# A change to a kernel

A Trainium2 kernel in raw Bass. Each change is traced through the code before it is run; then its result is given, and at the end why.

## The inputs

The reference program's inputs, by name, type and shape:

~~~text
x: float32 [16, 128, 256]
fside_S2_0: float32 [128]
ctx_2048: float32 [16, 128, 256]
L0_attn_W_Q: float32 [16, 256, 128]
L0_attn_b_Q: float32 [16, 128]
L0_attn_W_K: float32 [16, 256, 128]
L0_attn_b_K: float32 [16, 128]
L0_attn_W_V: float32 [16, 256, 128]
L0_attn_b_V: float32 [16, 128]
L0_attn_W_O: float32 [16, 128, 256]
L0_attn_b_O: float32 [256]
L0_xattn_k: float32 [16, 256]
L0_ffn_gate_w: float32 [16, 256]
L0_ffn_expert_gate_up: float32 [16, 352, 256]
L0_ffn_expert_down: float32 [16, 256, 176]
L0_ffn_shared_gate_up: float32 [1408, 256]
L0_ffn_shared_down: float32 [256, 704]
L0_ffn_shared_gate_vec: float32 [1, 256]
~~~

## The kernel

This version passes the check below. Parts that the changes do not touch are left out, as marked.

~~~python
import numpy as np
import concourse.bass as bass
from concourse import mybir
from contextlib import ExitStack
F32 = mybir.dt.float32
F32R = mybir.dt.float32r
ALU = mybir.AluOpType
ACT = mybir.ActivationFunctionType
AX = mybir.AxisListType
BATCH, SEQ, D = 16, 128, 256
HEADS, DH = 16, 128
PAIRS = HEADS // 2
GB = 4
GROUPS = BATCH // GB
GT = GB * SEQ
CH = D // 128
# ... lines 17 to 23 left out
W_USES = [W_AT.count(i) for i in range(WRING)]
W_NTH = [W_AT[:p].count(W_AT[p]) for p in range(PAIRS)]
W_BEFORE = [max(q for q in range(p + PAIRS) if W_AT[q % PAIRS] == W_AT[p]) for p in range(PAIRS)]
RANKS = 8
FILTERS = SEQ // RANKS
EXPERTS, TOPK, INTER, SHARED = 16, 4, 176, 704
IREST = INTER - 128
SBLK = 2 * SHARED // 128
SCH = (SHARED + 127) // 128
SLAST = SHARED - 128 * (SCH - 1)
LG = EXPERTS + 2
TOKENS = BATCH * SEQ
SLOTS = (TOKENS * TOPK + EXPERTS * 127) // 128
FILL = 7 * 4 * 128
ROWS = -(-(EXPERTS * TOKENS + SLOTS * 128) // FILL) * FILL
# ... lines 39 to 45 stand in the diff
TURNS = ((0, True), (1, True), (2, True), (0, False), (3, True), (1, False))
TURN_AT = (2, 2, 0, 1, 0, 1)
TURN_OF = {True: (0, 1, 2, 4), False: (3, 5)}
# ... lines 49 to 61 stand in the diff
    w_dram = nc.dram_tensor("w_dram", (PAIRS, 2, 128, CH, PW), F32, kind="Internal").ap()
    with ExitStack() as ctx:
        def sb(name, shape, dt=F32, c=ctx):
            return c.enter_context(nc.sbuf_tensor(name, shape, dt))
        def bank(name):
            return ctx.enter_context(nc.psum_tensor(name, [128, 512], F32))
        def sem(name):
            return ctx.enter_context(nc.semaphore(name))
        banks = [bank(f"bank{i}") for i in range(8)]
        x = sb("x", [128, BATCH, D])
        ident = sb("ident", [128, 128])
        stats = sb("stats", [128, BATCH, 6])
# ... lines 74 to 81 left out
        count = sb("count", [128, 2, 128], BF16)
        route = sb("route", [128, 3 * EXPERTS + 2 + BATCH + 1])
        iota = route[:, 0:EXPERTS]
        ebase = route[:, EXPERTS:2 * EXPERTS]
        tiles128 = route[:, 2 * EXPERTS:3 * EXPERTS]
        slot_n = route[:, 3 * EXPERTS:3 * EXPERTS + 1]
        slot_row = route[:, 3 * EXPERTS + 1:3 * EXPERTS + 2]
        at = 3 * EXPERTS + 2
        token_id = route[:, at:at + BATCH]
        spare_id = route[:, at + BATCH:at + BATCH + 1]
# ... lines 92 to 94 left out
        found = sb("found", [128, SLOTS])
        token_at = sb("token_at", [128, SLOTS], U32)
# ... lines 97 to 114 left out
        before = sb("before", [128, EXPERTS])
# ... lines 116 to 123 left out
        xhat = sb("xhat", [128, GB, D], c=tctx)
# ... lines 125 to 133 left out
        wo = sb("wo", [128, HEADS, D], c=tctx)
        bqk = sb("bqk", [128, PAIRS, 4], c=tctx)
        bv = sb("bv", [128, HEADS], c=tctx)
        bo = sb("bo", [128, D], c=tctx)
# ... lines 138 to 141 left out
        zeros = sb("zeros", [128, 4, XW], c=tctx)
# ... lines 143 to 151 left out
        ctxg = sb("ctxg", [128, GB, D], c=xctx)
        xn = sb("xn", [128, GB, D], c=xctx)
        vcs = sb("vcs", [128, GB, D], c=xctx)
# ... lines 155 to 162 left out
        toep = sb("toep", [128, FILTERS, D], c=xctx)
# ... lines 164 to 166 left out
        xctx.close()
        ectx = ExitStack()
        gctx = ExitStack()
        gus_raw = sb("gus_raw", [128, CH, SBLK * 128], c=gctx)
        gctx.close()
        gus_lo = sb("gus_lo", [128, CH, SBLK * 128], F32R, ectx)
        gus_hi = sb("gus_hi", [128, CH, SBLK * 128], F32R, ectx)
        dns = sb("dns", [128, SCH, D], c=ectx)
        sg = [sb(f"sg{i}", [128, GT], c=ectx) for i in range(2)]
        hs = [sb(f"hs{i}", [128, GT], c=ectx) for i in range(2)]
        th = [sb("th0", [128, CH, GT], F32R, ectx)]
        tl = [sb("tl0", [128, CH, GT], F32R, ectx)]
# ... lines 179 to 185 stand in the diff
        gctx = ExitStack()
        xe_all = sb("xe_all", [128, 4, XW], c=gctx)
        xe = [xe_all[:, i, :] for i in range(4)]
        gctx.close()
        xh = sb("xh", [128, GB, XW], c=ectx)
        gctx = ExitStack()
        xe_hi = [sb(f"xe_hi{i}", [128, CH, 128], F32R, gctx) for i in range(2)]
        xe_lo = [sb(f"xe_lo{i}", [128, CH, 128], F32R, gctx) for i in range(2)]
        gctx.close()
        again = sb("again", [128, GB, D], c=ectx)
        gctx = ExitStack()
        gue_raw = sb("gue_raw", [128, EXPERTS, CH, 2 * INTER], c=gctx)
        gctx.close()
        gctx = ExitStack()
        ys = [sb(f"ys{j}", [128, SUMS, GB, D], c=gctx) for j in range(GROUPS)]
# ... lines 201 to 207 stand in the diff
        small_loaded = sem("small_loaded")
        wo_loaded = sem("wo_loaded")
        raw_loaded = [sem(f"raw_loaded{i}") for i in range(2)]
        w_stored = [sem(f"w_stored{i}") for i in range(WRING)]
        w_loaded = [sem(f"w_loaded{i}") for i in range(WRING)]
        w_hi_done = sem("w_hi_done")
        w_lo_done = sem("w_lo_done")
        stats_done = sem("stats_done")
        var_ready = sem("var_ready")
        rstd_ready = sem("rstd_ready")
        newton_done = sem("newton_done")
        xhat_ready = sem("xhat_ready")
# ... lines 220 to 261 left out
        down_loaded = sem("down_loaded")
# ... lines 263 to 272 left out
        tt_ready = sem("tt_ready")
# ... lines 274 to 294 left out
        gate_ready = sem("gate_ready")
        upb_ready = sem("upb_ready")
        sg_done = sem("sg_done")
        hm_done = sem("hm_done")
        hm_used = sem("hm_used")
        acc_added = sem("acc_added")
        et_ready = sem("et_ready")
        eh_hi_done = sem("eh_hi_done")
        eh_lo_done = sem("eh_lo_done")
        eup_ready = sem("eup_ready")
        es_done = sem("es_done")
# ... lines 306 to 311 stand in the diff
        stored = sem("stored")
        scattered = [sem(f"scattered{g}") for g in range(GROUPS)]
        xe_loaded = [sem(f"xe_loaded{i}") for i in range(4)]
        y_stored = [sem(f"y_stored{i}") for i in range(SUMS)]
        diag_ready, spread, spread_taken, matched, id_ready = [sem(n) for n in ("diag_ready", "spread", "spread_taken", "matched", "id_ready")]
        ys_loaded = [[sem(f"ys_loaded{i}_{j}") for j in range(GROUPS)] for i in range(SUMS)]
        sums_zero = sem("sums_zero")
        block = ctx.enter_context(nc.Block())
        def attention(step):
            for g in range(GROUPS):
                for p in range(PAIRS):
# ... lines 323 to 326 left out
        def _(sp):
# ... lines 328 to 334 left out
            def fill(n):
                rows = rows_dram[n * FILL:(n + 1) * FILL, :].rearrange("(n p r) d -> p n r d", p=128, r=4)
                sp.dma_start(rows, zeros[:].unsqueeze(1).to_broadcast([128, FILL // 512, 4, XW])).then_inc(zero_filled, 16)
            n = 0
            for p in range(PAIRS):
# ... lines 340 to 355 left out
                if p == 1:
                    sp.dma_start(skip[:], skip_in).then_inc(skip_loaded, 16)
                    sp.dma_start(same[:], same_in).then_inc(skip_loaded, 16)
                    sp.dma_start(toep[:], toep_in).then_inc(conv_loaded, 16)
                    sp.dma_start(ctxg[:], ctx_in[:, 0:GB, :]).then_inc(ctx_loaded, 16)
                    sp.dma_start(c_t[:], ctxt_in[0]).then_inc(ctxt_loaded, 16)
                    sp.dma_start(gate[:], gate_in).then_inc(consts_loaded, 16)
                    sp.dma_start(count[:], count_in).then_inc(consts_loaded, 16)
                    sp.dma_start(route[:], route_in).then_inc(consts_loaded, 16)
# ... lines 365 to 371 left out
            for g in range(1, GROUPS):
                for p in range(PAIRS):
# ... lines 374 to 377 left out
                    if g > 1 and p == 3:
                        sp.wait_ge(y_taken, FILTERS * (g - 1))
                        sp.dma_start(c_t[:], ctxt_in[g - 1]).then_inc(ctxt_loaded, 16)
# ... lines 381 to 384 left out
                    if g == 2 and p < SUMS:
                        rows = sums_dram[p].rearrange("(n p) d -> p n d", p=128)
                        sp.dma_start(rows, zeros[:, 0, 0:D].unsqueeze(1).to_broadcast([128, TOKENS // 128 + 1, D])).then_inc(sums_zero, 16)
                    if p == 5:
                        sp.wait_ge(skip_taken, 2 * g)
                        sp.dma_start(ctxg[:], ctx_in[:, g * GB:(g + 1) * GB, :]).then_inc(ctx_loaded, 16)
            sp.wait_ge(v_ready, 2 * PAIRS * GROUPS)
            sp.wait_ge(y_taken, FILTERS * (GROUPS - 1))
            sp.dma_start(c_t[:], ctxt_in[GROUPS - 1]).then_inc(ctxt_loaded, 16)
            sp.dma_start(gus_raw[:], gus_in).then_inc(gus_loaded, 16)
            sp.dma_start(dns[:], downs_in).then_inc(down_loaded, 16)
            sp.wait_ge(acc_taken, 2 * GROUPS)
            for part in range(4):
# ... lines 398 to 406 stand in the diff
            def slot_rows(s):
                return bass.ds(sp.value_load(table[1:2, s:s + 1], min_val=0, max_val=ROWS - 128), 128)
            def slot_load(s):
                sp.dma_start(xe[s % 4][:], rows_dram[slot_rows(s), :]).then_inc(xe_loaded[s % 4], 16)
            for s in range(4):
                slot_load(s)
            for s in range(SLOTS - 4):
                sp.wait_ge(et_ready, s + 1)
                sp.wait_ge(id_ready, s + 1)
                slot_load(s + 4)
            for i in LAST_SUMS:
                sp.wait_ge(y_stored[i], 16 * len(range(i, SLOTS, SUMS)))
# ... lines 419 to 431 left out
        def _(pe):
# ... lines 433 to 442 left out
            def token_turn(n):
                g, routed = TURNS[n]
# ... lines 445 to 448 left out
                for c in range(CH):
                    for b in range(GB):
                        src = xh[:, b, c * 128:(c + 1) * 128] if routed else again[:, b, c * 128:(c + 1) * 128]
                        last = nc.tensor.transpose(banks[c][:, b * 128:(b + 1) * 128], src, ident[:])
                    last.then_inc(tt_ready, 1)
            def token_logits(g, o):
# ... lines 455 to 459 left out
                for b in range(GB):
                    t = slice(b * 128, (b + 1) * 128)
# ... lines 462 to 465 left out
            def token_ranks(g, bank):
# ... lines 467 to 470 left out
                nc.tensor.matmul(o, count[:, 0, :], chosen[:].rearrange("p b e -> p (b e)"),
                                 start=True, stop=False)
                last = nc.tensor.matmul(o, count[:, 1, :],
                                        run[:, GB * g:GB * (g + 1), :].rearrange("p b e -> p (b e)"),
                                        start=False, stop=True)
                if g == GROUPS - 1:
                    last = nc.tensor.matmul(bank[:, 128:128 + EXPERTS], count[:, 1, :], run[:, BATCH, :],
# ... lines 478 to 592 left out
            def step(g, p, live, first):
# ... lines 594 to 616 left out
                if live(3):
# ... lines 618 to 624 left out
                    for b in range(GB):
                        for h in range(2):
                            last = nc.tensor.matmul(
                                acc[b // 2][:, (b % 2) * D:(b % 2 + 1) * D], z_t[h][:, b, :],
# ... lines 629 to 633 left out
                for h in range(2):
# ... lines 635 to 640 left out
                    if live(1):
# ... lines 642 to 646 left out
                        for b in range(GB):
                            t = slice(b * SEQ, (b + 1) * SEQ)
# ... lines 649 to 680 left out
                    pe.wait_ge(zt_taken, s * 2 - 2)
                    token_logits(g - 2, zt_bank)
                if p == 1 and g == GROUPS:
                    pe.wait_ge(back_added, 2 * (GROUPS - 1))
                    token_turn(2)
            attention(step)
            def shared_block(blk, o, q):
                f = slice(blk * 128, (blk + 1) * 128)
                return product3_at(o[:], [(gus_hi[:, c, f], gus_lo[:, c, f], th[q][:, c, :], tl[q][:, c, :])
                                       for c in range(CH)])
            def shared_up(k, i, gates=True, ups=True):
                n, q = k * SCH + i, SHARED_AT[k]
# ... lines 693 to 698 stand in the diff
                    pe.wait_ge(gus_lo_done, 1)
                    pe.wait_ge(s_taken, 2 * PAIRS * GROUPS)
                    pe.wait_ge(zt_taken, 2 * PAIRS * GROUPS)
                if i == 0:
                    pe.wait_ge(tl_done, CH * ((2, 3, 5, 4)[k] + 1))
                if n > 1:
                    pe.wait_ge(sg_done, n - 1)
                    if i == 1:
                        pe.wait_ge(hm_done, n - 1)
                if k == GROUPS - 1 and i < 2:
                    pe.wait_ge(eh_done, SLOTS - 1 + i)
# ... lines 710 to 715 stand in the diff
                    shared_block(SCH - 1 + i, banks[4 + at], q).then_inc(upb_ready, 1)
            def shared_down(k, i):
                n = k * SCH + i
                pe.wait_ge(hm_done, n + 1)
                if n == 0:
                    pe.wait_ge(down_loaded, 16)
                    pe.wait_ge(acc_taken, 2 * GROUPS)
                if i == 0 and k:
                    pe.wait_ge(acc_added, GB * k)
                if i == 0 and k == GROUPS - 1:
                    pe.wait_ge(ey_taken, SLOTS)
                for b in range(GB):
                    last = nc.tensor.matmul(banks[6 + b // 2][:, (b % 2) * D:(b % 2 + 1) * D],
                                            hs[n % 2][:, b * 128:(b + 1) * 128], dns[:, i, :],
                                            start=(i == 0 and b % 2 == 0), stop=(i == SCH - 1), skip_group_check=True)
# ... lines 731 to 738 left out
                last.then_inc(et_ready, 1)
            def slot_up(s, e):
                pe.wait_ge(eh_lo_done, s + 1)
                if s >= 2:
                    pe.wait_ge(eh_done, s - 1)
                product3(banks[2 + s % 2][:, 0:2 * INTER],
                         [(xe_hi[s % 2][:, c, :], xe_lo[s % 2][:, c, :],
                           gue_hi[:, e, c, :].rearrange("p a n -> p (a n)"),
                           gue_lo[:, e, c, :].rearrange("p a n -> p (a n)"))
                          for c in range(CH)]).then_inc(eup_ready, 1)
            def slot_turn(s):
# ... lines 750 to 755 stand in the diff
            def slot_down(s, e):
                pe.wait_ge(eht_taken, s + 1)
                if s >= 2:
                    pe.wait_ge(ey_taken, s - 1)
# ... lines 760 to 769 stand in the diff
                shared_up(k, i)
                n = k * SCH + i - 1
                if n >= 0 and not (k == 2 and i == 0) and not (k == 3 and i == 0):
                    shared_down(n // SCH, n % SCH)
            def conv(lo, hi, skipped=None):
                for f in range(lo, hi):
                    if f == skipped:
                        continue
                    if f > 1:
                        pe.wait_ge(y_taken, FILTERS * (GROUPS - 1) + f - 1)
                    cross_conv(GROUPS - 1, f, banks[f % 2])
# ... lines 781 to 821 left out
            shared_down(1, SCH - 1)
# ... lines 823 to 826 left out
            nc.tensor.transpose(banks[1][0:2, 256:384], slot[:], ident[:]).then_inc(slot_turned, 1)
            pe.wait_ge(diag_ready, 1)
            nc.tensor.matmul(banks[1][:, 384:512], count[:, 1, :], diag[:], start=True, stop=True,
                             skip_group_check=True).then_inc(spread, 1)
            for i in range(3, SCH):
                unit(2, i)
            pe.wait_ge(table_ready, 1)
            pe.wait_ge(spread_taken, 1)
            slot_transpose(0)
            slot_transpose(1)
            shared_down(2, SCH - 1)
# ... lines 838 to 843 stand in the diff
                    slot_up(s, experts[s % 4])
                if s + 1 < SLOTS:
                    experts[(s + 1) % 4] = slot_expert(s + 1)
                if s + 2 < SLOTS:
                    slot_transpose(s + 2)
                if s >= 2:
                    slot_down(s - 2, experts[(s - 2) % 4])
                if s == SLOTS:
                    shared_up(GROUPS - 1, 0, ups=False)
                if 1 <= s <= SLOTS:
                    slot_turn(s - 1)
                if s == SLOTS:
                    shared_up(GROUPS - 1, 0, gates=False)
            for i in range(1, SCH):
                unit(GROUPS - 1, i)
            shared_down(GROUPS - 1, SCH - 1)
        @block.scalar
        def _(act):
            def split_hi(n):
# ... lines 863 to 867 left out
                nc.scalar.copy(w_hi[:, W_AT[p], n % CH, :], raw[n % 2][:]).then_inc(w_hi_done, 1)
            def route_exp(g):
                bs = slice(g * GB, (g + 1) * GB)
# ... lines 871 to 878 left out
            def take_turned(dst, h, ready, taken):
                for c in range(CH):
                    act.wait_ge(ready, 2 * h + c + 1)
                    nc.scalar.copy(dst[:, c * GB:(c + 1) * GB, :],
                                   banks[c][:].rearrange("p (b t) -> p b t", b=GB)).then_inc(taken, 1)
            def tokens_high(n):
                for c in range(CH):
                    act.wait_ge(tt_ready, CH * n + c + 1)
                    if n == 1 and c == 0:
                        act.wait_ge(logit_ready, 1)
                    if n == 4 and c == 0:
                        act.wait_ge(gate_ready, SCH)
                        act.wait_ge(logit_ready, 3)
                    if n == 5 and c == 0:
                        act.wait_ge(gate_ready, 2 * SCH)
                    nc.scalar.copy(th[TURN_AT[n]][:, c, :], banks[c][:]).then_inc(th_done, 1)
            def beside_first(g, p, live):
                if g == 1 and p == 1:
                    act.wait_ge(consts_loaded, 3 * 16)
                    nc.scalar.copy(gate_hi[:], gate[:]).then_inc(gate_hi_done, 1)
# ... lines 899 to 903 left out
            def step(g, p, live, first):
# ... lines 905 to 912 left out
                for half in range(2):
                    if live(1):
# ... lines 915 to 917 left out
                        nc.scalar.copy(v[(p - 1) % 2][:, 2 * half:2 * half + 2, :],
                                       v_bank[half][:].rearrange("p (b n) -> p b n", b=2)).then_inc(v_taken, 1)
                if p == 0 and live(0):
                    for c in range(CH):
                        act.wait_ge(xt_ready, g * 2 + c + 1)
                        nc.scalar.copy(xt_hi[:, c, :], proj[c][:]).then_inc(xt_hi_done, 1)
# ... lines 924 to 931 left out
                if live(2):
                    for i in range(4):
                        h = i % 2
                        if i < 2:
# ... lines 936 to 938 left out
                            nc.scalar.copy(prob_t[h][:], pt_bank[:].rearrange("p (b n) -> p b n", b=GB)).then_inc(pt_taken, 1)
# ... lines 940 to 960 left out
            def expert_high(lo, hi):
                for e in range(lo, hi):
# ... lines 963 to 965 left out
                    nc.scalar.copy(gue_hi[:, e], gue_raw[:, e]).then_inc(gue_hi_done, 1)
            def shared_silu(k, i):
                n = k * SCH + i
                act.wait_ge(gate_ready, n + 1)
                if n > 1:
                    act.wait_ge(hm_done, n - 1)
                if i < SCH - 1:
                    nc.scalar.activation(sg[n % 2][:], banks[2 + shared_bank(k, i)][:], ACT.Silu).then_inc(sg_done, 1)
                else:
                    nc.scalar.activation(sg[n % 2][128 - SLAST:128, :], banks[2 + shared_bank(k, i)][0:SLAST, :],
                                         ACT.Silu).then_inc(sg_done, 1)
            act.wait_ge(gus_loaded, 16)
            nc.scalar.copy(gus_hi[:], gus_raw[:]).then_inc(gus_hi_done, 1)
# ... lines 979 to 991 left out
            expert_high(4, EARLY)
            root(BATCH - GB, BATCH)
            shared_silu(1, 1)
            shared_silu(1, 2)
            tokens_high(4)
            expert_high(EARLY, EARLY + 2)
            shared_silu(1, 3)
            expert_high(EARLY + 2, EARLY + 4)
            route_exp(GROUPS - 1)
            shared_silu(1, 4)
            expert_high(EARLY + 4, EARLY + 6)
# ... lines 1003 to 1010 stand in the diff
                    act.wait_ge(eup_ready, s - 1)
# ... lines 1012 to 1025 stand in the diff
                if s < SLOTS:
                    slot_silu(s)
                if s + 2 < SLOTS:
                    slot_high(s + 2)
                if s >= 1:
                    slot_turned_take(s - 1)
            for i in range(SCH):
                shared_silu(GROUPS - 1, i)
        @block.gpsimd
        def _(pool):
            nc.gpsimd.memset(zeros[:], 0.0).then_inc(zero_ready, 1)
            def core_step(g, p, live, first):
                s = g * PAIRS + p
                for m in range(2):
# ... lines 1040 to 1044 left out
                    if m == 0 and live(1):
                        pool.wait_ge(rtotal_ready, s * 2 - 1)
                        nc.gpsimd.tensor_tensor(prob[0][:], prob[0][:],
                                                rtotal[:, 0, :].unsqueeze(2).to_broadcast([128, GB, SEQ]),
                                                ALU.mult).then_inc(prob_ready[0], 1)
                        pool.wait_ge(prob_ready[0], s)
                if p == 5 and live(0):
# ... lines 1052 to 1054 left out
                    nc.gpsimd.tensor_tensor(xg, xg, bo[:].unsqueeze(1).to_broadcast([128, GB, D]),
                                            ALU.add).then_inc(bo_added, 1)
                    pool.wait_ge(bo_added, g + 1)
            def pool_rot(m, s):
                nc.gpsimd.tensor_tensor(rot[m][0][0:64, :], turn[m][0][0:64, :], turn[m][3][0:64, :],
                                        ALU.subtract).then_inc(rot_pool, 1)
# ... lines 1061 to 1077 left out
            def cross_kv(h, f):
                u = FILTERS * h + f
                ch = slice(f * RANKS, (f + 1) * RANKS)
# ... lines 1081 to 1088 left out
                nc.gpsimd.tensor_tensor(kv[f % 4][:], c_t[:, :, ch].unsqueeze(3).to_broadcast(wide),
                                        v_t[:, :, ch].unsqueeze(2).to_broadcast(wide), ALU.mult).then_inc(kv_ready, 1)
# ... lines 1091 to 1115 left out
            for s in range(SLOTS):
# ... lines 1117 to 1120 left out
                nc.gpsimd.indirect_dma_start(
                    sums_dram[s % SUMS], bass.IndirectOffsetOnAxis(ap=token_at[:, s:s + 1], axis=0), ysb[s % YBUFS][:], None,
                    compute_op=ALU.add).then_inc(y_stored[s % SUMS], 16)
        @block.vector
        def _(dve):
# ... lines 1126 to 1148 left out
            def token_roots(lo, hi):
# ... lines 1150 to 1152 left out
                nc.vector.tensor_tensor(n, r, r, ALU.mult).then_inc(newton_done, 1)
                dve.wait_ge(newton_done, 4 * k + 1)
                nc.vector.tensor_tensor(n, n, v, ALU.mult).then_inc(newton_done, 1)
                dve.wait_ge(newton_done, 4 * k + 2)
                nc.vector.tensor_scalar(n, n, -0.5, 1.5, ALU.mult, ALU.add).then_inc(newton_done, 1)
                dve.wait_ge(newton_done, 4 * k + 3)
                nc.vector.tensor_tensor(r, r, n, ALU.mult).then_inc(newton_done, 1)
                dve.wait_ge(newton_done, 4 * k + 4)
            def normalise(dst, b, done):
                nc.vector.tensor_scalar(dst, x[:, b, :], mv[:, b, 0:1], rstd[:, b:b + 1],
                                        ALU.subtract, ALU.mult).then_inc(done, 1)
            token_stats(0, GB)
            def split_lo(n):
                dve.wait_ge(w_hi_done, n + 1)
                at = W_AT[n // CH]
                nc.vector.tensor_tensor(w_lo[:, at, n % CH, :], raw[n % 2][:],
                                        w_hi[:, at, n % CH, :].bitcast(F32), ALU.subtract).then_inc(w_lo_done, 1)
            def step(g, p, live, first):
# ... lines 1171 to 1174 left out
                if p == 0 and live(0):
                    for c in range(CH):
                        dve.wait_ge(xt_hi_done, g * 2 + c + 1)
                        nc.vector.tensor_tensor(xt_lo[:, c, :], proj[c][:], xt_hi[:, c, :].bitcast(F32),
                                                ALU.subtract).then_inc(xt_lo_done, 1)
# ... lines 1180 to 1191 left out
                if live(1):
                    for h in range(2):
                        dve.wait_ge(s_ready, s * 2 - 2 + h + 1)
                        nc.vector.scalar_tensor_tensor(
                            prob[h][:], score[h][:].rearrange("p (b t) -> p b t", b=GB), SCALE,
                            mask[:].unsqueeze(1).to_broadcast([128, GB, SEQ]), ALU.mult, ALU.add).then_inc(s_taken, 1)
# ... lines 1198 to 1203 left out
                for m in range(2):
                    t = turn[m]
                    if live(0):
                        for i in range(2):
# ... lines 1208 to 1211 left out
                            last = nc.vector.scalar_tensor_tensor(
                                turn_all[m][:, 2 * i:2 * i + 2, :], qk_bank[2 * m + i][:].unsqueeze(1).to_broadcast([128, 2, GT]),
                                bqk[:, p, 2 * m + i:2 * m + i + 1],
                                trig[:].rearrange("p a b t -> p a (b t)"), ALU.add, ALU.mult)
# ... lines 1216 to 1218 left out
                for m in range(2):
                    t = turn[m]
                    if live(0):
# ... lines 1222 to 1224 left out
                        nc.vector.tensor_tensor(rot[m][1][0:64, :], t[0][64:128, :], t[3][64:128, :],
                                                ALU.subtract).then_inc(rot_dve, 1)
# ... lines 1227 to 1229 left out
                if live(1):
                    dve.wait_ge(rtotal_ready, s * 2)
                    nc.vector.tensor_tensor(prob[1][:], prob[1][:],
                                            rtotal[:, 1, :].unsqueeze(2).to_broadcast([128, GB, SEQ]),
                                            ALU.mult).then_inc(prob_ready[1], 1)
# ... lines 1235 to 1241 left out
            def cross_head(h):
# ... lines 1243 to 1253 left out
                nc.vector.scalar_tensor_tensor(vcs[:], xn[:], skip[:], ctxg[:], ALU.mult, ALU.mult).then_inc(vcs_ready, 1)
            def cross_skip(h, j, o):
                dve.wait_ge(skip_summed, 2 * h + j + 1)
                b = slice(2 * j, 2 * j + 2)
                nc.vector.tensor_tensor(vcs[:, b, :], o[:].rearrange("p (b n) -> p b n", b=2),
                                        ctxg[:, b, :], ALU.mult).then_inc(skip_taken, 1)
            def cross_mult(h, f, o):
                u = FILTERS * h + f
                wide = [128, CH * GB, RANKS, RANKS]
                ch = slice(f * RANKS, (f + 1) * RANKS)
# ... lines 1264 to 1266 left out
                nc.vector.tensor_tensor(zc[f % 2][:], o[:].rearrange("p (n j i) -> p n j i", j=RANKS, i=RANKS),
                                        c_t[:, :, ch].unsqueeze(2).to_broadcast(wide), ALU.mult).then_inc(y_taken, 1)
# ... lines 1269 to 1281 left out
            def tokens_low(n):
                at = TURN_AT[n]
                for c in range(CH):
                    dve.wait_ge(th_done, CH * n + c + 1)
                    nc.vector.tensor_tensor(tl[at][:, c, :], banks[c][:], th[at][:, c, :].bitcast(F32),
                                            ALU.subtract).then_inc(tl_done, 1)
# ... lines 1288 to 1292 left out
            def logits_take(g, bank):
                bs = slice(g * GB, (g + 1) * GB)
                dve.wait_ge(logit_ready, g + 1)
                nc.vector.tensor_copy(logit[:, bs, :], bank[:, 0:GB * LG].rearrange("p (b e) -> p b e", b=GB)).then_inc(logit_taken, 1)
            def route_choose(g):
                bs = slice(g * GB, (g + 1) * GB)
# ... lines 1299 to 1306 left out
                nc.vector.tensor_copy(xh[:, :, D:D + TOPK], topf[:, :, 0:TOPK])
# ... lines 1308 to 1323 left out
            def route_shift(g):
                bs = slice(g * GB, (g + 1) * GB)
                nc.vector.tensor_tensor(expw[:, bs, 0:TOPK], top[:, bs, 0:TOPK],
                                        top[:, bs, 0:1].to_broadcast([128, GB, TOPK]), ALU.subtract)
                nc.vector.tensor_scalar(expw[:, bs, TOPK], logit[:, bs, EXPERTS], -1.0, None, ALU.mult).then_inc(shifted, 1)
            def route_weights(g):
                bs = slice(g * GB, (g + 1) * GB)
# ... lines 1331 to 1337 left out
                nc.vector.tensor_tensor(weight[:, bs], expw[:, bs, 0:TOPK],
                                        wsum[:, bs].unsqueeze(2).to_broadcast([128, GB, TOPK]), ALU.mult).then_inc(weight_step, 1)
                dve.wait_ge(weight_step, 3 * g + 3)
                nc.vector.tensor_copy(xh[:, :, D + TOPK:TOKEN_AT], weight[:, bs, :])
            def route_place(g, bank):
# ... lines 1343 to 1346 left out
                stepped(nc.vector.tensor_tensor(place[:], hit[g % 2][:], pos[:].unsqueeze(2).to_broadcast([128, GB, TOPK, EXPERTS]),
                                                ALU.mult))
# ... lines 1349 to 1354 left out
            def slot_table():
# ... lines 1356 to 1362 left out
                stepped(nc.vector.tensor_tensor(m, m, ntile[:].unsqueeze(1).to_broadcast(wide), ALU.mult))
                stepped(nc.vector.tensor_reduce(ends[:], m, AX.X, ALU.add))
                nc.vector.tensor_scalar(skipped[:], ntile[:], -128.0, float(TOKENS), ALU.mult, ALU.add)
                stepped(nc.vector.tensor_scalar(before[:], ends[:], slot_n, None, ALU.is_le))
                stepped(nc.vector.tensor_tensor(skipped[:], skipped[:], before[:], ALU.mult))
# ... lines 1368 to 1372 left out
                nc.vector.tensor_scalar(diag[:], ident[:], slot[:, 0:1], None, ALU.mult).then_inc(diag_ready, 1)
# ... lines 1374 to 1378 left out
            def shared_mult(k, i):
                n = k * SCH + i
# ... lines 1381 to 1383 left out
                if i < SCH - 1:
                    dve.wait_ge(upb_ready, k * (SCH - 1) + i + 1)
                    nc.vector.tensor_tensor(hs[n % 2][:], banks[4 + shared_bank(k, i)][:], sg[n % 2][:], ALU.mult).then_inc(hm_done, 1)
                else:
                    h = slice(128 - SLAST, 128)
                    nc.vector.tensor_tensor(hs[n % 2][h, :], banks[2 + shared_bank(k, i)][h, :], sg[n % 2][h, :], ALU.mult).then_inc(hm_done, 1)
            def shared_add(k):
                dve.wait_ge(hm_used, SCH * (k + 1))
                for b in range(GB):
                    t = SHARED_OF[k] * GB + b
                    nc.vector.scalar_tensor_tensor(x[:, t, :], banks[6 + b // 2][:, (b % 2) * D:(b % 2 + 1) * D],
                                                   share[:, t:t + 1], x[:, t, :], ALU.mult, ALU.add).then_inc(acc_added, 1)
            def tokens_normal(g):
# ... lines 1397 to 1399 left out
                for b in range(GB):
                    normalise(xh[:, b, 0:D], g * GB + b, xh_ready)
            def tokens_again(g):
                if g:
                    dve.wait_ge(tt_ready, CH * 4)
                for b in range(GB):
                    normalise(again[:, b, :], g * GB + b, xs_ready)
            def expert_low(e):
                dve.wait_ge(gue_hi_done, e + 1)
                nc.vector.tensor_tensor(gue_lo[:, e], gue_raw[:, e], gue_hi[:, e].bitcast(F32), ALU.subtract).then_inc(gue_lo_done, 1)
            def beside(g, p, live):
                h = g - 1
                if g == 1 and p == 1:
                    dve.wait_ge(gate_hi_done, 1)
                    nc.vector.tensor_tensor(gate_lo[:], gate[:], gate_hi[:].bitcast(F32), ALU.subtract).then_inc(gate_lo_done, 1)
# ... lines 1415 to 1429 left out
                if g == GROUPS and p == 1:
# ... lines 1431 to 1433 left out
                    nc.vector.tensor_tensor(gus_lo[:], gus_raw[:], gus_hi[:].bitcast(F32), ALU.subtract).then_inc(gus_lo_done, 1)
# ... lines 1435 to 1510 left out
            tokens_low(4)
            shared_mult(1, 3)
            for e in range(4):
                expert_low(e)
            logits_take(last, banks[0])
            route_choose(last)
            route_shift(last)
            shared_mult(1, 4)
            route_weights(last)
            route_place(last, banks[1])
            counts_take()
# ... lines 1522 to 1527 stand in the diff
                if i == 0:
                    slot_table()
                if i == 2:
                    slot_table_take()
                for _ in range(2):
# ... lines 1533 to 1538 stand in the diff
                    dve.wait_ge(eup_ready, s - 1)
                nc.vector.tensor_tensor(xe_lo[s % 2][:], banks[s % 2][:, 0:D].rearrange("p (c t) -> p c t", c=CH),
# ... lines 1541 to 1548 stand in the diff
                    dve.wait_ge(y_stored[(s - YBUFS) % SUMS], 16 * ((s - YBUFS) // SUMS + 1))
# ... lines 1550 to 1555 stand in the diff
                                               xe[s % 4][:, D + TOPK:TOKEN_AT], ALU.is_equal, ALU.mult).then_inc(matched, 1)
                nc.vector.tensor_scalar(token_at[:, s:s + 1], xe[s % 4][:, TOKEN_AT:TOKEN_AT + 1], FAR, spare_id,
                                        ALU.add, ALU.min)
                dve.wait_ge(matched, s + 1)
                nc.vector.tensor_reduce(found[:, s:s + 1], match[:, s % 2], AX.X, ALU.add).then_inc(id_ready, 1)
            dve.wait_ge(spread_taken, 1)
            slot_low(0)
            slot_ids(0)
# ... lines 1564 to 1570 stand in the diff
                    slot_mult(s)
                if s + 2 < SLOTS:
                    slot_low(s + 2)
# ... lines 1574 to 1579 stand in the diff
                if nth:
                    dve.wait_ge(comb_done, GROUPS * nth)
                nc.vector.tensor_tensor(xj, xj, ys[j][:, LAST_SUMS[nth]], ALU.add).then_inc(comb_done, 1)
            dve.wait_ge(acc_added, GB * (GROUPS - 1))
            for i in range(SCH):
                shared_mult(GROUPS - 1, i)
                if 1 <= i <= 4:
                    for j in range(2):
                        combine((i - 1) // 2, 2 * ((i - 1) % 2) + j)
            for j in range(GROUPS):
                combine(SUMS - 1, j)
# ... lines 1591 to 1597 stand in the diff
    a = np.asarray
    def qk(w):
        return a(w).reshape(PAIRS, 2, CH, 128, 64, 2).transpose(0, 2, 3, 5, 1, 4).reshape(PAIRS, CH, 128, 256)
    wv = a(L0_attn_W_V).reshape(PAIRS, 2, CH, 128, DH).transpose(0, 2, 3, 1, 4).reshape(PAIRS, CH, 128, 256)
    wqkv = np.concatenate([qk(L0_attn_W_Q), qk(L0_attn_W_K), wv], axis=3)
    def bias(b):
        return a(b).reshape(PAIRS, 2, 64, 2).transpose(1, 2, 0, 3).reshape(128, PAIRS, 2)
    freqs = np.outer(np.arange(SEQ, dtype=np.float32),
                     (1.0 / np.float32(10000.0) ** (np.arange(0, DH, 2, dtype=np.float32) / DH)).astype(np.float32))
    gate = np.zeros((LG, D), np.float32)
    gate[:EXPERTS], gate[EXPERTS] = a(L0_ffn_gate_w), a(L0_ffn_shared_gate_vec)[0]
# ... lines 1609 to 1616 stand in the diff
    downs[128 - SLAST:, SCH - 1] = sdn[full:]
    e, n = np.arange(EXPERTS), np.arange(128)[:, None]
    ids = n + 128 * np.arange(BATCH) - int(FAR)
    spare = TOKENS + n
    route = np.concatenate([np.tile(np.concatenate([e, TOKENS * e, 128 * e]), (128, 1)), n, 128 * n, ids, spare], 1)
    kpad = np.pad(a(L0_xattn_k), ((0, 0), (SEQ, 0)))
    count = np.stack([np.triu(np.ones((128, 128)), 1), np.ones((128, 128))], 1)
    return {
        "x": a(x).transpose(1, 0, 2),
        "wqkv": wqkv,
        "bqk": np.concatenate([bias(L0_attn_b_Q), bias(L0_attn_b_K)], axis=2),
        "bv": a(L0_attn_b_V).T,
        "wo": a(L0_attn_W_O).transpose(1, 0, 2),
        "bo": a(L0_attn_b_O),
        "trig": np.tile(np.stack([np.cos(freqs).T, np.sin(freqs).T], 1)[:, :, None, :], (2, 1, GB, 1)).astype(np.float32),
        "mask": np.where(np.tril(np.ones((SEQ, SEQ), bool)), 0.0, MASKED).astype(np.float32),
        "ident": np.eye(128, dtype=np.float32),
        "ctx": a(ctx_2048).transpose(1, 0, 2),
        "ctxt": a(ctx_2048).reshape(GROUPS, GB, SEQ, CH, 128).transpose(0, 4, 3, 1, 2).reshape(GROUPS, 128, CH * GB, SEQ),
        "skip": a(fside_S2_0).reshape(SEQ, 1),
        "toep": np.stack([kpad[:, SEQ - p:SEQ - p + D] for p in range(SEQ)]),
        "same": np.kron(np.eye(FILTERS), np.ones((RANKS, RANKS))).astype(np.float32),
# ... lines 1639 to 1645 stand in the diff
    }
def kernel(**inputs):
    import concourse.bacc as bacc
    from concourse.bass_utils import run_bass_kernel_spmd
    laid_out = layouts(**inputs)
    nc = bacc.Bacc("TRN2", target_bir_lowering=False, num_devices=1)
    arrays, args = {}, []
    for name in _INS:
        array = np.ascontiguousarray(laid_out[name])
        arrays[f"in_{name}"] = array
        args.append(nc.dram_tensor(f"in_{name}", array.shape, mybir.dt.from_np(array.dtype), kind="ExternalInput").ap())
    out = nc.dram_tensor("out", (SEQ, BATCH, D), F32, kind="ExternalOutput").ap()
# ... lines 1658 to 1660 left out
~~~

## The check

Each version is built for the chip and then run in the instruction-level simulator with its race detector on. The run must end, and the outputs must be finite and agree with the reference within bounds. A version can fail by a data race, a semaphore race, a deadlock, NaN or inf, wrong values, a read of memory that it has not written, or a refusal by the build. The simulator fills memory that was never written with NaN and refuses most reads of bytes that still belong to an earlier tile.

## Change 1, to the kernel above

~~~diff
--- before.py
+++ after.py
@@ -39,7 +39,7 @@
 XW = D + 2 * TOPK + 1
 TOKEN_AT = D + 2 * TOPK
 FAR = 100000.0
-YBUFS = 4
+YBUFS = 3
 SUMS = 3
 LAST_SUMS = [(SLOTS + i) % SUMS for i in range(SUMS)]
 CROSS_AT = 130724
@@ -49,13 +49,14 @@
 SHARED_OF = (2, 0, 1, 3)
 SHARED_AT = (0, 1, 1, 0)
 EARLY = EXPERTS // 2
+PARTS_DOWN = EXPERTS // GB
 def shared_bank(k, i):
     return (i + (SLOTS if k == GROUPS - 1 else 0)) % 2
 U32 = mybir.dt.uint32
 I32 = mybir.dt.int32
 BF16 = mybir.dt.bfloat16
 def decoder(nc, x_in, wqkv_in, bqk_in, bv_in, wo_in, bo_in, trig_in, mask_in, ident_in,
-            ctx_in, ctxt_in, skip_in, toep_in, same_in, gate_in, gue_in, gus_in, down_in, downs_in,
+            ctx_in, ctxt_in, skip_in, toep_in, same_in, gate_in, gue_in, gus_in, down_in, down2_in, downs_in,
             count_in, route_in, out):
     rows_dram = nc.dram_tensor("xs", (ROWS, XW), F32, kind="Internal").ap()
     sums_dram = [nc.dram_tensor(f"sums{i}", (TOKENS + 128, D), F32, kind="Internal").ap() for i in range(SUMS)]
@@ -179,7 +180,9 @@
         gctx = ExitStack()
         ysb = [sb(f"ysb{i}", [128, D], c=gctx) for i in range(YBUFS)]
         eh = [sb(f"eh{i}", [128, 256], c=gctx) for i in range(2)]
-        eht = [sb(f"eht{i}", [128, 2, 128], c=gctx) for i in range(2)]
+        eht = [sb(f"eht{i}", [128, 128], c=gctx) for i in range(2)]
+        rest_hi = [sb(f"rest_hi{i}", [128, 128], F32R, gctx) for i in range(2)]
+        rest_lo = [sb(f"rest_lo{i}", [128, 128], F32R, gctx) for i in range(2)]
         gctx.close()
         th += [sb("th1", [128, CH, GT], F32R, ectx), th_early]
         tl += [sb("tl1", [128, CH, GT], F32R, ectx), tl_early]
@@ -201,7 +204,8 @@
         gctx.close()
         gue_lo = sb("gue_lo", [128, EXPERTS, CH, 2 * INTER], F32R, ectx)
         gue_hi = sb("gue_hi", [128, EXPERTS, CH, 2 * INTER], F32R, ectx)
-        dne = sb("dne", [128, EXPERTS, 2, D], c=ectx)
+        dne = sb("dne", [128, EXPERTS, D], c=ectx)
+        dnp = sb("dnp", [128, EXPERTS, D], F32R, ectx)
         ectx.close()
         x_in_sem = [sem(f"x_loaded{g}") for g in range(GROUPS)]
         ident_loaded = sem("ident_loaded")
@@ -306,6 +310,10 @@
         eh_done = sem("eh_done")
         eht_ready = sem("eht_ready")
         eht_taken = sem("eht_taken")
+        rest_hi_done = sem("rest_hi_done")
+        rest_lo_done = sem("rest_lo_done")
+        dnp_hi_done = sem("dnp_hi_done")
+        dnp_lo_done = sem("dnp_lo_done")
         ey_ready = sem("ey_ready")
         ey_taken = sem("ey_taken")
         comb_done = sem("comb_done")
@@ -398,9 +406,8 @@
                 e = slice(part * EXPERTS // 4, (part + 1) * EXPERTS // 4)
                 sp.dma_start(gue_raw[:, e], gue_in[:, e]).then_inc(gue_loaded, 16)
             sp.wait_ge(back_ready, 2 * GROUPS)
-            for part in range(2):
-                e = slice(part * EXPERTS // 2, (part + 1) * EXPERTS // 2)
-                sp.dma_start(dne[:, e], down_in[:, e]).then_inc(down_loaded, 16)
+            sp.dma_start(dnp[:].bitcast(F32), down2_in).then_inc(down_loaded, 16)
+            sp.dma_start(dne[:], down_in).then_inc(down_loaded, 16)
             for g in range(GROUPS):
                 sp.wait_ge(scattered[g], 16 * GB * TOPK)
             sp.wait_ge(table_ready, 1)
@@ -693,6 +700,7 @@
                 at = shared_bank(k, i)
                 if not gates:
                     pe.wait_ge(eht_taken, SLOTS - 1)
+                    pe.wait_ge(rest_lo_done, SLOTS - 1)
                     shared_block(SCH - 1 + i, banks[4 + at], q).then_inc(upb_ready, 1)
                     return
                 if n == 0:
@@ -710,6 +718,7 @@
                 shared_block(i if i < SCH - 1 else 2 * (SCH - 1), banks[2 + at], q).then_inc(gate_ready, 1)
                 if k == GROUPS - 1 and i == 1:
                     pe.wait_ge(eht_taken, SLOTS)
+                    pe.wait_ge(rest_lo_done, SLOTS)
                 if i < SCH - 1 and ups:
                     if n > 1:
                         pe.wait_ge(hm_done, n - 1)
@@ -750,6 +759,7 @@
                 pe.wait_ge(eh_done, s + 1)
                 if s >= 2:
                     pe.wait_ge(eht_taken, s - 1)
+                    pe.wait_ge(rest_lo_done, s - 1)
                 nc.tensor.transpose(banks[4 + s % 2][:, 0:128], eh[s % 2][:, 0:128], ident[:])
                 nc.tensor.transpose(banks[4 + s % 2][:, 128:256], eh[s % 2][:, 128:256],
                                     ident[:]).then_inc(eht_ready, 1)
@@ -760,10 +770,13 @@
                 else:
                     pe.wait_ge(acc_added, GB * 3)
                 o = banks[6 + s % 2][:, 0:D]
-                nc.tensor.matmul(o, eht[s % 2][:, 0, :], dne[:, e, 0, :].rearrange("p a n -> p (a n)"),
-                                 start=True, stop=False)
-                nc.tensor.matmul(o, eht[s % 2][:, 1, :], dne[:, e, 1, :].rearrange("p a n -> p (a n)"),
-                                 start=False, stop=True).then_inc(ey_ready, 1)
+                w1 = dne[:, e, :].rearrange("p a n -> p (a n)")
+                w2 = dnp[:, e, :].rearrange("p a n -> p (a n)")
+                nc.tensor.matmul(o, eht[s % 2][:], w1, start=True, stop=False)
+                pe.wait_ge(rest_hi_done, s + 1)
+                nc.tensor.matmul(o, rest_hi[s % 2][:], w2, start=False, stop=False)
+                pe.wait_ge(rest_lo_done, s + 1)
+                nc.tensor.matmul(o, rest_lo[s % 2][:], w2, start=False, stop=True).then_inc(ey_ready, 1)
             def slot_expert(s):
                 return bass.ds(pe.value_load(table[0:1, s:s + 1], min_val=0, max_val=EXPERTS - 1), 1)
             def unit(k, i):
@@ -838,6 +851,8 @@
             pe.wait_ge(gue_hi_done, EXPERTS)
             pe.wait_ge(gue_lo_done, EXPERTS)
             pe.wait_ge(down_loaded, 3 * 16)
+            pe.wait_ge(dnp_hi_done, PARTS_DOWN)
+            pe.wait_ge(dnp_lo_done, PARTS_DOWN)
             experts = [slot_expert(0), None, None, None]
             for s in range(SLOTS + 2):
                 if s < SLOTS:
@@ -1003,8 +1018,19 @@
             shared_silu(1, 5)
             tokens_high(5)
             expert_high(EARLY + 6, EXPERTS)
+            def rest_high(part):
+                e = slice(part * GB, (part + 1) * GB)
+                if part == 0:
+                    act.wait_ge(down_loaded, 3 * 16)
+                    act.wait_ge(tt_ready, CH * len(TURNS))
+                act.wait_ge(dnp_lo_done, part)
+                nc.scalar.copy(again[0:64].bitcast(F32R), dnp[0:64, e].bitcast(F32))
+                nc.scalar.copy(dnp[64:128, e], dnp[64:128, e].bitcast(F32)).then_inc(dnp_hi_done, 1)
             for i in range(SCH):
                 shared_silu(2, i)
+                if i < PARTS_DOWN:
+                    rest_high(i)
+            act.wait_ge(dnp_lo_done, PARTS_DOWN)
             def slot_high(s):
                 act.wait_ge(et_ready, s + 1)
                 if s >= 2:
@@ -1012,14 +1038,17 @@
                 nc.scalar.copy(xe_hi[s % 2][:], banks[s % 2][:, 0:D].rearrange("p (c t) -> p c t", c=CH)).then_inc(eh_hi_done, 1)
             def slot_silu(s):
                 act.wait_ge(eup_ready, s + 1)
-                if s >= 2:
-                    act.wait_ge(eht_ready, s - 1)
-                nc.scalar.activation(eh[s % 2][:, 0:INTER], banks[2 + s % 2][:, 0:INTER], ACT.Silu).then_inc(es_done, 1)
+                if s < 2:
+                    act.wait_ge(hm_done, 3 * SCH)
+                else:
+                    act.wait_ge(eh_done, s - 1)
+                nc.scalar.activation(sg[(s + 1) % 2][:, 0:INTER], banks[2 + s % 2][:, 0:INTER], ACT.Silu).then_inc(es_done, 1)
             def slot_turned_take(s):
                 act.wait_ge(eht_ready, s + 1)
                 if s >= 2:
                     act.wait_ge(ey_ready, s - 1)
-                nc.scalar.copy(eht[s % 2][:], banks[4 + s % 2][:, 0:256].rearrange("p (c t) -> p c t", c=2)).then_inc(eht_taken, 1)
+                nc.scalar.copy(rest_hi[s % 2][:], banks[4 + s % 2][:, 128:256]).then_inc(rest_hi_done, 1)
+                nc.scalar.copy(eht[s % 2][:], banks[4 + s % 2][:, 0:128]).then_inc(eht_taken, 1)
             slot_high(0)
             slot_high(1)
             for s in range(SLOTS + 1):
@@ -1522,6 +1551,10 @@
             shared_mult(1, 5)
             tokens_low(5)
             shared_add(1)
+            def rest_low(part):
+                e = slice(part * GB, (part + 1) * GB)
+                dve.wait_ge(dnp_hi_done, part + 1)
+                nc.vector.tensor_tensor(dnp[0:64, e], dnp[0:64, e].bitcast(F32), again[0:64], ALU.subtract).then_inc(dnp_lo_done, 1)
             e = 4
             for i in range(SCH):
                 shared_mult(2, i)
@@ -1533,6 +1566,8 @@
                     if e < EXPERTS:
                         expert_low(e)
                         e += 1
+                if i < PARTS_DOWN:
+                    rest_low(i)
             def slot_low(s):
                 dve.wait_ge(eh_hi_done, s + 1)
                 if s >= 2:
@@ -1541,8 +1576,11 @@
                                         xe_hi[s % 2][:].bitcast(F32), ALU.subtract).then_inc(eh_lo_done, 1)
             def slot_mult(s):
                 dve.wait_ge(es_done, s + 1)
-                h = eh[s % 2][:, 0:INTER]
-                nc.vector.tensor_tensor(h, banks[2 + s % 2][:, INTER:2 * INTER], h, ALU.mult).then_inc(eh_done, 1)
+                if s >= 2:
+                    dve.wait_ge(eht_ready, s - 1)
+                h, up = sg[(s + 1) % 2][:, 0:INTER], banks[2 + s % 2][:, INTER:2 * INTER]
+                nc.vector.tensor_tensor(eh[s % 2][:, 0:INTER], up, h, ALU.mult)
+                nc.vector.tensor_tensor(eh[s % 2][:, 192:192 + IREST], up[:, 128:INTER], h[:, 128:INTER], ALU.mult).then_inc(eh_done, 1)
             def slot_out(s):
                 dve.wait_ge(ey_ready, s + 1)
                 if s >= YBUFS:
@@ -1550,6 +1588,12 @@
                 dve.wait_ge(id_ready, s + 1)
                 nc.vector.tensor_scalar(ysb[s % YBUFS][:], banks[6 + s % 2][:, 0:D], found[:, s:s + 1], None,
                                         ALU.mult).then_inc(ey_taken, 1)
+            def slot_rest(s):
+                dve.wait_ge(eht_taken, s + 1)
+                if s >= 2:
+                    dve.wait_ge(ey_ready, s - 1)
+                nc.vector.tensor_tensor(rest_lo[s % 2][64:128, :], banks[4 + s % 2][64:128, 128:256],
+                                        rest_hi[s % 2][64:128, :].bitcast(F32), ALU.subtract).then_inc(rest_lo_done, 1)
             def slot_ids(s):
                 dve.wait_ge(xe_loaded[s % 4], 16 * (s // 4 + 1))
                 nc.vector.scalar_tensor_tensor(match[:, s % 2], xe[s % 4][:, D:D + TOPK], slot_e[:, s:s + 1],
@@ -1564,7 +1608,9 @@
             slot_low(1)
             slot_ids(1)
             for i in range(2):
-                nc.vector.memset(eh[i][:, INTER:256], 0.0)
+                nc.vector.memset(eh[i][:, INTER:192], 0.0)
+                nc.vector.memset(eh[i][:, 192 + IREST:256], 0.0)
+                nc.vector.memset(rest_lo[i][0:64, :].bitcast(F32), 0.0)
             shared_add(2)
             for s in range(SLOTS + 2):
                 if s < SLOTS:
@@ -1574,6 +1620,8 @@
                     slot_ids(s + 2)
                 if s >= 2:
                     slot_out(s - 2)
+                if 1 <= s <= SLOTS:
+                    slot_rest(s - 1)
             def combine(nth, j):
                 xj = x[:, GB * j:GB * (j + 1), :]
                 dve.wait_ge(ys_loaded[LAST_SUMS[nth]][j], 16)
@@ -1591,7 +1639,7 @@
             dve.wait_ge(comb_done, SUMS * GROUPS)
             shared_add(GROUPS - 1)
 _INS = ["x", "wqkv", "bqk", "bv", "wo", "bo", "trig", "mask", "ident", "ctx", "ctxt", "skip", "toep", "same", "gate",
-        "gue", "gus", "down", "downs", "count", "route"]
+        "gue", "gus", "down", "down2", "downs", "count", "route"]
 def layouts(x, fside_S2_0, ctx_2048, L0_attn_W_Q, L0_attn_b_Q, L0_attn_W_K, L0_attn_b_K, L0_attn_W_V, L0_attn_b_V,
             L0_attn_W_O, L0_attn_b_O, L0_xattn_k, L0_ffn_gate_w, L0_ffn_expert_gate_up, L0_ffn_expert_down,
             L0_ffn_shared_gate_up, L0_ffn_shared_down, L0_ffn_shared_gate_vec):
@@ -1609,8 +1657,8 @@
     sgu, full = a(L0_ffn_shared_gate_up), 128 * (SCH - 1)
     gus = np.concatenate([sgu[:full], sgu[SHARED:SHARED + full], sgu[full:SHARED], sgu[SHARED + full:]])
     dwn = a(L0_ffn_expert_down).transpose(2, 0, 1)
-    down = np.zeros((128, EXPERTS, 2, D), np.float32)
-    down[:, :, 0], down[:IREST, :, 1] = dwn[:128], dwn[128:]
+    down2 = np.zeros((128, EXPERTS, D), np.float32)
+    down2[:IREST], down2[64:64 + IREST] = dwn[128:], dwn[128:]
     sdn = a(L0_ffn_shared_down).T
     downs = np.zeros((128, SCH, D), np.float32)
     downs[:, :SCH - 1] = sdn[:full].reshape(SCH - 1, 128, D).transpose(1, 0, 2)
@@ -1639,7 +1687,8 @@
         "gate": gate.reshape(LG, CH, 128).transpose(2, 1, 0),
         "gue": a(L0_ffn_expert_gate_up).reshape(EXPERTS, 2 * INTER, CH, 128).transpose(3, 0, 2, 1),
         "gus": gus.reshape(SBLK * 128, CH, 128).transpose(2, 1, 0),
-        "down": down,
+        "down": dwn[:128],
+        "down2": down2,
         "downs": downs,
         "count": count.astype(mybir.dt.np(BF16)),
         "route": route.astype(np.float32),
~~~

### Trace

1. Hunks in order.
- YBUFS goes 4 to 3; PARTS_DOWN = 16 // 4 = 4; `down2_in` is a new argument.
- eht becomes [128,128]; rest_hi and rest_lo (F32R, two of each) are new.
- dne becomes [128,16,256] and dnp (F32R) has the same shape.
- Four semaphores are added: rest_hi_done, rest_lo_done, dnp_hi_done, dnp_lo_done.
- SP loads dnp, then dne, on down_loaded.
- PE gets rest_lo_done waits before the reuse of banks 4 and 5, slot_down has three matmuls, and the slot loop waits for the dnp sems.
- ACT gets rest_high; slot_silu writes sg; slot_turned_take makes two copies.
- DVE gets rest_low, a doubled slot_mult, slot_rest, and new memsets.
- The host lays out down and down2.

2. Space. The closed gctx held 4 + 2 + 2 = 8 KiB (ysb, eh, eht). Now ysb takes 3, eh 2, eht 1, rest_hi 1, rest_lo 1, again 8 KiB. The overlay th1 plus tl1 is 4 + 4 KiB, so later addresses stay put. dne was 16·2·256·4 = 32 KiB; dne and dnp take 16 + 16 over the same range. The SP load keeps its `back_ready, 2 * GROUPS` guard, and that guard covers the identical bytes.

3. Overlay lifetime: can a new small buffer be written while PE reads th1/tl1? SHARED_AT gives index 1 to k = 1 and 2. DVE reaches the `rest_lo[i][0:64, :]` memset after shared_mult(2,5), which stands behind the last gate block of k=2. ACT writes rest_hi and eht after eht_ready, which PE gives after its own k=2 matmuls and after eh_done. Both are ordered.

4. down_loaded: dns, dnp and dne give 16 each, total 48, matching `3 * 16` on PE and ACT. The number and place of the increments after dns are unchanged, so the wait for 16 keeps the same set behind it.

5. rest_high and rest_low. SCH = 6, so i = 0..3 runs four parts of four experts: 0:4, 4:8, 8:12, 12:16. `again` is [128,4,256] and `dnp[0:64, e]` is [64,4,256], so shapes agree. Is `again` still read by PE? Its last turn is n=5, and `tt_ready, CH * len(TURNS)` is 12, after that turn's last transpose. Part p waits dnp_lo_done p before overwriting `again`, so rest_low(p-1) has finished reading it. DVE waits dnp_hi_done p+1, attached to the second ACT copy; the skill page on PSUM gives ScalarE a strict FIFO queue, though that alone is not a completion statement. The first copy ends up ordered if completion on ACT follows the queue. The printed route_shift uses this form on DVE, with an unsignalled op before `shifted`; for ACT no printed twin exists. This stays a small residue.

6. Can those loops lock? DVE iteration 0 does shared_mult(2,0), slot_table, two expert_low, then rest_low(0), which needs ACT rest_high(0) after shared_silu(2,0). That needs only the DMA and turns already made. ACT rest_high(1) needs rest_low(0). PE unit(2,2) needs hm_done 14, from DVE iteration 1, reached after rest_low(0). At i=2 slot_table_take needs PE work after unit(2,2), whose silu(2,2) needs hm_done 13; ACT gets there past rest_high(1). No cycle. The local `e = slice(...)` does not touch the outer counter e.

7. Arithmetic. After the split, dnp rows 64..111 hold hi(w), rows 0..47 hold w − hi(w), and rows 48..63 and 112..127 are zeros from down2. eh columns: 0..175 product, 176..191 zero, 192..239 a copy of 128..175, 240..255 zero; every column is written. Transposed, rest rows sit at 0..47 and 64..111. rest_hi·dnp gives hi·lo + hi·hi; rest_lo, zero below row 64, gives lo·hi. The three terms match a split product, with only lo·lo dropped. `dwn` is (176,16,256); `dwn[:128]` fits dne, and `dwn[128:]` has 48 rows for each slice of down2. _INS order matches the signature.

8. sg as scratch. Slot 0 uses sg[1] and slot 1 uses sg[0]; both wait hm_done 18, all of k = 0..2. Slot 40 uses sg[1] after eh_done 39, which is slot 38's reader. SLOTS = 10224 // 128 = 79. At the end shared_silu(3,0) writes sg[0], last read by slot 77; ACT has passed eht_ready 79, itself behind eh_done 79. Closed.

9. eh reuse: slot_mult(s) waits eht_ready s−1, so transpose s−2 is done. Its two outputs are disjoint, and eh_done is on the second. The VectorE page warns about unfenced read-after-write; neither op reads the other's output.

10. Banks 4 and 5. ACT copies columns 128:256 and then 0:128. DVE slot_rest reads rows 64:128 only after eht_taken s+1, so the two engines do not meet in the bank, given step 5's completion order. PE slot_turn(s) waits eht_taken and rest_lo_done s−1. Tail: shared_bank(3,0) = 79 % 2 = 1, bank 5, last used by slot 77, and rest_lo_done 78 covers it. For i=1 bank 4 held slot 78, and 79 covers it.

11. rest_hi is rewritten after ey_ready s−1, the final matmul of slot s−2, which itself needed rest_lo_done s−1; that orders both readers. rest_lo waits the same. In slot_rest the SBUF input, PSUM input and output all start at partition 64, with one PSUM input. rest_low's two SBUF inputs both start at 0. slot_mult mixes one PSUM with one SBUF input. Matmul operands pair F32 with F32 and F32R with F32R.

12. The slot loop for deadlock, iteration s:
- PE does slot_up(s), transpose(s+2), slot_down(s−2), slot_turn(s−1).
- slot_down(s−2) needs rest_lo_done s−1, given in DVE iteration s−1.
- slot_turn(s−1) needs eh_done s, also DVE iteration s−1.
- ACT take(s−1) then runs, and DVE slot_rest(s−1) after slot_out(s−2), whose ey_ready PE has already given.
- For s=79, slot_rest(78) runs; PE slot_down(78) at s=80 finds 79.
- For s=79 the PE `gates=False` wait for 78 was met in DVE iteration 78.
Everything advances.

13. YBUFS = 3: slot 3 waits y_stored[0] ≥ 16, slot 4 y_stored[1] ≥ 16, slot 78 y_stored[0] ≥ 16·26; all name the scatter of slot s−3. The Pool waits are left out, but its index uses the same `s % YBUFS`.

14. Builder rules: rest_lo's lower half is zeroed through a bitcast to F32 and read as F32R. Zero is exact either way. The Trainium skill does not say whether such a producer is refused; a residue remains.

15. Weighing. No certain fault stands. The riskiest new access is DVE's slot_rest read of bank 4/5 beside ACT and PE, closed by `dve.wait_ge(eht_taken, s + 1)` and `pe.wait_ge(rest_lo_done, s - 1)`. Residues are the completion order of paired ACT copies and the F32R memset. The forecast is a pass.

Verdict before the run: it passes the check (chance of passing: 80 in 100).

### Result

The version passed the check. It also gave the right result on a Trainium2 chip.

## Why change 1 passed

A near version failed with a data race:

~~~text
PsumBankConflict: PSUM bank conflict (core 0): DVE READ(bank4) and the earlier Activation READ(bank4) both use PSUM bank 4, partitions 64-95, and nothing orders them: the earlier instruction is Activation instruction #558 and engine DVE is only synchronized with Activation instructions through #557.
Prior Instruction I-11604 : ACT TensorCopy out=[dt.float32@eht0_set:[[128, 128], [1, 128]]] in=[dt.float32@bank4_set:[[512, 128], [1, 128]]]  update:S[eht_taken]++1
[cut]
~~~

From that version to this one:

~~~diff
--- before.py
+++ after.py
@@ -1590,5 +1590,5 @@
                                         ALU.mult).then_inc(ey_taken, 1)
             def slot_rest(s):
-                dve.wait_ge(rest_hi_done, s + 1)
+                dve.wait_ge(eht_taken, s + 1)
                 if s >= 2:
                     dve.wait_ge(ey_ready, s - 1)
~~~

The easiest place to break is bank 4 or 5 after a turn. ACT makes two copies from it, columns 128:256 into `rest_hi` and then 0:128 into `eht`. DVE's `slot_rest` reads `banks[4 + s % 2][64:128, 128:256]` from the same bank. Disjoint columns do not help: the PSUM page says two engines on one bank and 32-partition quadrant collide, reads against reads included.

What keeps it right is `dve.wait_ge(eht_taken, s + 1)`. That increment sits on the second copy, so both ACT reads are behind it. The near version waited for `rest_hi_done`, which only the first copy increments. That satisfies the data need of the subtraction, but leaves the `eht` copy free to overlap. The message names that pair: ACT #558, the copy into `eht0_set` that updates `eht_taken`, against a DVE read of bank4 in partitions 64-95. DVE was synchronized only through #557, likely the `rest_hi` copy.

On the other side, `pe.wait_ge(rest_lo_done, s - 1)` in `slot_turn` and the waits for `SLOTS - 1` and `SLOTS` in `shared_up` keep PE off the bank until DVE has read it. The rule comes from the message and the PSUM page.

The trace in hindsight. The forecast was right. Step 10 decided it, and step 15 named the very wait that the near version lacks. Step 10 leaned on step 5's open point, whether the signal of ACT's second copy also covers the first. The message counts ACT "through #557", in issue order, so the checker credits earlier ACT instructions, and this version passed there and gave the right result on the chip. Step 14's doubt over the F32 memset of `rest_lo` is settled too: the build accepts it. Step 13 left the Pool's waits unseen, and step 6 took the PE work around `slot_table_take` partly from left-out lines; the pass supports both.

To carry over. When a second engine starts reading a PSUM bank that another engine empties in several copies, check that its wait covers the last copy touching that bank and quadrant (unless that copy itself waits for the read), not merely the copy whose result it needs; disjoint columns and read-only access do not excuse it.
